# A change to a kernel

A Trainium2 kernel in raw Bass. Each change is traced through the code before it is run; then its result is given, and at the end why.

## The inputs

The reference program's inputs, by name, type and shape:

~~~text
x: float32 [4, 512, 256]
ctx_1024: float32 [4, 512, 256]
g_xattn: float32 [1]
g_ffn: float32 [1]
L0_ffn_gate_w: float32 [16, 256]
L0_ffn_up_w: float32 [16, 1024, 256]
L0_ffn_up_b: float32 [16, 1024]
L0_ffn_gw: float32 [16, 1024, 256]
L0_ffn_gb: float32 [16, 1024]
L0_ffn_down_w: float32 [16, 256, 1024]
L0_ffn_down_b: float32 [16, 256]
L0_ffn_sh_gate_w: float32 [512, 256]
L0_ffn_sh_up_w: float32 [512, 256]
L0_ffn_sh_down_w: float32 [256, 512]
~~~

## The kernel

This version passes the check below. Parts that the changes do not touch are left out, as marked.

~~~python
import concourse.bass as bass
from concourse import mybir
from contextlib import ExitStack
# ... lines 4 to 9 stand in the diff
B, S, D = 4, 512, 256
ST = S // P
NT = B * ST
KC = D // P
NK = 32
W = S // NK
CELL = W + 1
# ... lines 17 to 25 stand in the diff
E_, CAP, F = 16, 256, 1024
FT = F // P
SH = 512
SF = SH // P
NTOK = B * S
HROW = D + E_
SEG = 8
SEGT = NTOK // SEG
def prepare_distances(nc, h):
    ctx = ExitStack()
    with ctx:
        sb = lambda name, shape, dt=F32: ctx.enter_context(nc.sbuf_tensor(name, shape, dt))
        sem = lambda name: ctx.enter_context(nc.semaphore(name))
        X = h["X"]
        C = h["C"]
        ident = h["ident"]
        XN = sb("XN", [P, NT, D])
        CT = sb("CT", [P, KC, B, S])
        XT = sb("XT", [P, KC, B, S])
        XSQ = sb("XSQ", [P, KC, B, S])
        junk = sb("junkA", [P, D])
# ... lines 47 to 50 left out
        bbrow = sb("bbrow", [1, B, S])
        ones = sb("onesA", [P, P])
        d2 = sb("d2", [P, B, S])
# ... lines 54 to 57 left out
        pidx = sb("pidx", [P, 2], I32)
# ... lines 59 to 71 left out
        block = ctx.enter_context(nc.Block())
        dd = h["dd"]
        @block.sync
        def _(sp):
            sp.dma_start(C[:, :, :], h["ctx"].rearrange("b (t p) d -> p (b t) d", p=P)).then_inc(c_in, 16)
            sp.wait_ge(zero_ready, 1)
            sp.dma_start(dd[:, 0:PAD, :], zpad[:, :].rearrange("p (r c) -> p r c", c=CELL)).then_inc(pad_out, 16)
            sp.dma_start(dd[:, PAD + S:DROWS, :], zpad[:, :].rearrange("p (r c) -> p r c", c=CELL)).then_inc(pad_out, 16)
            for it in range(ST):
                sp.wait_ge(w_evA, 2 * (it + 1))
                sp.wait_ge(w_evD, 2 * (it + 1))
                sp.dma_start(dd[:, PAD + it * P:PAD + (it + 1) * P, :], dt_[it % 2][:, :, :]).then_inc(d_out[it % 2], 16)
            sp.wait_ge(d_out0, 32)
            sp.wait_ge(d_out1, 32)
            sp.wait_ge(pad_out, 32)
        @block.gpsimd
        def _(pool):
            nc.gpsimd.memset(ident[:, :], 0.0).then_inc(pch, 1)
            pool.wait_ge(pch, 1)
            nc.gpsimd.affine_select(out=ident[:, :], in_=ident[:, :], compare_op=ALU.not_equal, fill=1.0, base=0,
                                    pattern=[[-1, P]], channel_multiplier=1).then_inc(ident_ready, 1)
            nc.gpsimd.memset(ones[:, :], 1.0).then_inc(ones_ready, 1)
            nc.gpsimd.memset(zpad[:, :], 0.0).then_inc(zero_ready, 1)
            nc.gpsimd.iota(pidx[:, 0:1], pattern=[[0, 1]], base=0, channel_multiplier=1).then_inc(pidx_ready, 1)
        @block.scalar
        def _(act):
            act.dma_start(X[:, :, :], h["x"].rearrange("b (t p) d -> p (b t) d", p=P)).then_inc(x_in, 16)
            act.wait_ge(c_in, 16)
            for i in range(NT):
                nc.scalar.activation(junk[:, :], C[:, i, :], ACT.Square, accum_out=aa[:, i:i + 1]).then_inc(ach, 1)
# ... lines 102 to 104 left out
            for g in range(KC * B):
                act.wait_ge(c_T, g + 1)
                nc.scalar.activation(CT[:, g % KC, g // KC, :], bank[g % 4][:, :], ACT.Copy, scale=-2.0).then_inc(c_Te, 1)
# ... lines 108 to 110 left out
            for it in range(ST):
# ... lines 112 to 116 left out
                for g in (0, 2):
# ... lines 118 to 120 left out
                    nc.scalar.activation(dt_[it % 2][:, :, 1 + 4 * g:5 + 4 * g].rearrange("p i w -> p w i"),
                                         bank[g][:, :].rearrange("p (w i) -> p w i", w=4), ACT.Copy).then_inc(w_evA, 1)
        @block.vector
        def _(dve):
            n = [0]
            def link(ins):
                n[0] += 1
                ins.then_inc(vch, 1)
                dve.wait_ge(vch, n[0])
            nc.vector.memset(lnhalf[:, :], -0.6931471805599453)
            dve.wait_ge(pidx_ready, 1)
# ... lines 132 to 137 stand in the diff
                last = nc.vector.bn_stats(bnst[:, i, :], X[:, i, :])
            link(last)
            for i in range(NT):
                last = nc.vector.bn_aggr(mv[:, i, :], bnst[:, i, :])
            link(last)
            nc.vector.tensor_scalar(out=sd[:, 0, :], in0=mv[:, :, 1], scalar1=EPS, scalar2=None, op0=ALU.add).then_inc(var_ready, 1)
            dve.wait_ge(root_ready, 1)
            dve.wait_ge(var_ready, 1)
            link(nc.vector.reciprocal(sd[:, 2, :], sd[:, 1, :]))
            link(nc.vector.tensor_tensor(out=sd[:, 3, :], in0=sd[:, 0, :], in1=sd[:, 2, :], op=ALU.mult))
            link(nc.vector.tensor_tensor(out=sd[:, 2, :], in0=sd[:, 3, :], in1=sd[:, 1, :], op=ALU.add))
            link(nc.vector.tensor_scalar(out=sd[:, 3, :], in0=sd[:, 2, :], scalar1=0.5, scalar2=None, op0=ALU.mult))
            link(nc.vector.reciprocal(sd[:, 2, :], sd[:, 3, :]))
            for i in range(NT):
                nc.vector.tensor_scalar(out=XN[:, i, :], in0=X[:, i, :], scalar1=mv[:, i, 0:1], scalar2=sd[:, 2, i:i + 1],
                                        op0=ALU.subtract, op1=ALU.mult).then_inc(xn_ready, 1)
# ... lines 154 to 159 left out
            for it in range(ST):
                if it:
                    dve.wait_ge(w_T, 4 * it)
                for b in range(B):
                    dve.wait_ge(d_done, 4 * it + b + 1)
                    nc.vector.tensor_scalar(out=d2[:, b, :], in0=bank[4 + b][:, :], scalar1=aa[:, b * ST + it:b * ST + it + 1],
                                            scalar2=TINY, op0=ALU.add, op1=ALU.max).then_inc(d_evac, 1)
# ... lines 167 to 171 left out
                nc.vector.tensor_tensor(out=root[:, :, :], in0=root[:, :, :], in1=XSQ[:, 0, :, :], op=ALU.add).then_inc(newton, 1)
# ... lines 173 to 181 left out
        def _(pe):
# ... lines 183 to 191 left out
            for g in range(KC * B):
                pe.wait_ge(xn_ready, (g // KC + 1) * ST)
# ... lines 194 to 208 left out
            for it in range(ST):
# ... lines 210 to 220 left out
                rv = root[:, :, :].rearrange("p b (k w) -> p (b k) w", w=W)
                for w in range(W):
                    last = nc.tensor.transpose(bank[w // 4][:, (w % 4) * P:(w % 4 + 1) * P], rv[:, :, w], ident[:, :])
                    if w % 4 == 3:
                        last.then_inc(w_T, 1)
def accumulate_costs(nc, h):
    ctx = ExitStack()
# ... lines 228 to 493 stand in the diff
        sb = lambda name, shape, dt=F32: ctx.enter_context(nc.sbuf_tensor(name, shape, dt))
        sem = lambda name: ctx.enter_context(nc.semaphore(name))
        X, ident, ids = h["X"], h["ident"], h["ids"]
        H = sb("H", [P, NT, D])
        HT = sb("HT", [P, KC, NTOK])
        bnst = sb("bnstR", [P, NT, 6])
        mv = sb("mvR", [P, NT, 2])
        sd = sb("sdR", [P, 4, NT])
        gw = sb("gwR", [E_, D])
        gz = sb("gz", [P, KC, SEG, P])
        swn = sb("swn", [P, 2, SF, D])
        sdn = sb("sdn", [P, KC, SH])
        swT = sb("swT", [P, 2, KC, SH])
        sdT = sb("sdT", [P, SF, D])
        sil = sb("sil", [P, 2, 512])
        hid = sb("hid", [P, 2, SF, 512])
        sout = sb("sout", [P, 2, 2 * D])
        score = sb("score", [P, SEGT])
        scT = sb("scT", [P, 2, P])
        junk = sb("junkR", [P, SEGT])
        T = sb("T", [P, 8])
        bit = sb("bit", [P, 1], I32)
# ... lines 516 to 537 left out
        s_done, s_ready, c_ready, t_done = sem("s_doneR"), sem("s_readyR"), sem("c_readyR"), sem("t_doneR")
# ... lines 539 to 547 left out
        block = ctx.enter_context(nc.Block())
        @block.sync
        def _(sp):
            sp.dma_start(gw[:, :], h["gate_w"]).then_inc(gw_in, 16)
            sp.dma_start(swn[:, 0, :, :], h["sh_gate_w"].rearrange("(t p) d -> p t d", p=P)).then_inc(w_in, 16)
            sp.dma_start(swn[:, 1, :, :], h["sh_up_w"].rearrange("(t p) d -> p t d", p=P)).then_inc(w_in, 16)
            sp.dma_start(sdn[:, :, :], h["sh_down_w"].rearrange("(t p) f -> p t f", p=P)).then_inc(w_in, 16)
            sp.wait_ge(h_ready, NT)
            sp.dma_start(hx[:, 0:D].rearrange("(t p) d -> p t d", p=P), H[:, :, :]).then_inc(hx_out, 16)
            sp.wait_ge(scT_ready, 1)
            hv = hx[:, D:HROW].rearrange("(s f p) e -> p f s e", f=2, p=P)
            for f in range(2):
                sp.dma_start(hv[:, f, :, :], scT[:, f, :].rearrange("p (s e) -> p s e", e=E_)).then_inc(hx_out, 16)
            av = accum.rearrange("(t p) d -> p t d", p=P)
            for n in range(2 * B):
                sp.wait_ge(so_ready, n + 1)
                sp.dma_start(av[:, 2 * n:2 * n + 2, :], sout[:, n % 2, :].rearrange("p (t d) -> p t d", t=2)).then_inc(so_out[n % 2], 16)
            sp.wait_ge(hx_out, 48)
            for i in range(2):
                sp.wait_ge(so_out[i], 16 * B)
        @block.gpsimd
        def _(pool):
            nc.gpsimd.iota(iot[:, :], pattern=[[1, P]], base=0, channel_multiplier=0).then_inc(pch, 1)
            nc.gpsimd.iota(posi[:, 2, 0:1], pattern=[[0, 1]], base=0, channel_multiplier=1).then_inc(pch, 1)
            nc.gpsimd.memset(gz[:, :, :, :], 0.0).then_inc(pch, 1)
            nc.gpsimd.memset(zero[:, :], 0.0).then_inc(pch, 1)
            nc.gpsimd.iota(bit[:, :], pattern=[[0, 1]], base=1 << ROUNDS, channel_multiplier=0).then_inc(pch, 1)
            nc.gpsimd.memset(T[:, :], 0.0).then_inc(pch, 1)
        @block.scalar
        def _(act):
# ... lines 578 to 592 left out
            for g in range(6):
                act.wait_ge(sw_T, g + 1)
                dst = swT[:, g // 2, g % 2, :] if g < 4 else sdT[:, 2 * (g - 4):2 * (g - 4) + 2, :].rearrange("p f d -> p (f d)")
# ... lines 596 to 610 left out
        def _(dve):
            n = [0]
            def link(ins):
                n[0] += 1
                ins.then_inc(vch, 1)
                dve.wait_ge(vch, n[0])
# ... lines 617 to 652 left out
            with dve.Fori(0, ROUNDS) as r:
# ... lines 654 to 658 left out
                nc.vector.tensor_scalar(out=junk[:, :], in0=score[:, :], scalar1=T[:, 1:2], scalar2=0.0, op0=ALU.is_ge, op1=ALU.add,
                                        accum_out=cnt[:, 0:1]).then_inc(t_done, 1)
# ... lines 661 to 666 left out
            nc.vector.tensor_scalar(out=gt[:, :], in0=score[:, :], scalar1=T[:, 0:1], scalar2=0.0, op0=ALU.is_gt, op1=ALU.add,
                                    accum_out=cnt[:, 0:1])
            nc.vector.tensor_scalar(out=eq[:, :], in0=score[:, :], scalar1=T[:, 0:1], scalar2=0.0, op0=ALU.is_equal, op1=ALU.add,
                                    accum_out=cnt[:, 1:2]).then_inc(t_done, 1)
# ... lines 671 to 722 left out
        def _(pe):
# ... lines 724 to 773 left out
            for g in range(6):
                if g >= 2:
                    pe.wait_ge(sw_Te, g - 1)
                for t in range(4):
                    if g < 4:
                        src = swn[:, g // 2, t, (g % 2) * P:(g % 2 + 1) * P]
                    else:
                        src = sdn[:, t % 2, (2 * (g - 4) + t // 2) * P:(2 * (g - 4) + t // 2 + 1) * P]
# ... lines 782 to 806 left out
def run_experts(nc, h):
    ctx = ExitStack()
    with ctx:
        sb = lambda name, shape, dt=F32: ctx.enter_context(nc.sbuf_tensor(name, shape, dt))
        sem = lambda name: ctx.enter_context(nc.semaphore(name))
        two = lambda name: [sem(f"{name}{i}") for i in range(2)]
        ident, ids = h["ident"], h["ids"]
# ... lines 814 to 824 left out
        tr = [ctx.enter_context(nc.psum_tensor(f"tr{i}", [P, 512], F32)) for i in range(3)]
# ... lines 826 to 833 left out
        block = ctx.enter_context(nc.Block())
        NG = 13
        uses = [5, 4, 4]
        WU, WG, WD = 0, FT * D, 2 * FT * D
# ... lines 838 to 846 left out
        def _(sp):
            sp.dma_start(bn[:, 0, :], h["up_b"].rearrange("e (t p) -> (e t) p", p=P)).then_inc(bn_in, 16)
            sp.dma_start(bn[:, 1, :], h["gb"].rearrange("e (t p) -> (e t) p", p=P)).then_inc(bn_in, 16)
            def load(n, k):
                    e = n * 2 + k
                    sp.dma_start(wn[k][:, WU:WG].rearrange("p (o t d) -> p o t d", o=1, t=FT), up_w[:, one(e), :, :]).then_inc(w_in[k], 16)
                    sp.dma_start(wn[k][:, WG:WD].rearrange("p (o t d) -> p o t d", o=1, t=FT), gw[:, one(e), :, :]).then_inc(w_in[k], 16)
                    sp.dma_start(wn[k][:, WD:].rearrange("p (o t f) -> p o t f", o=1, t=KC), dw[:, one(e), :, :]).then_inc(w_in[k], 16)
                    sp.dma_start(db[k][:, :].rearrange("p (o d) -> p o d", o=1), dbv[:, one(e), :]).then_inc(w_in[k], 16)
            for k in range(2):
                load(0, k)
            with sp.Fori(1, PAIRS) as n:
                for k in range(2):
                    sp.wait_ge(tr_done[2], n * 8 + (4 * k - 4))
                    sp.wait_ge(ou[k], n)
                    load(n, k)
        @block.gpsimd
        def _(pool):
# ... lines 865 to 890 left out
        def sources(q, k):
            if q < 8:
                m, kc, hf = q // 4, (q % 4) // 2, q % 2
                base = (WU, WG)[m]
# ... lines 895 to 906 left out
        def _(pe):
# ... lines 908 to 955 left out
        def _(act):
            def take(n, k):
                for q in range(0, NG, 3):
                    act.wait_ge(tr_done[0], n * 10 + (k * 5 + q // 3 + 1))
                    ins = nc.scalar.activation(target(q, k), tr[0][:, :], ACT.Copy)
# ... lines 961 to 983 left out
        def _(dve):
# ... lines 985 to 989 left out
            def hidden(n, k, e):
                for ft in range(FT):
                    dve.wait_ge(s_rdy, n * (2 * FT) + (k * FT + ft + 1))
                    dve.wait_ge(u_done, n * (2 * FT) + (k * FT + ft + 1))
                    col = bass.ds(e * FT + ft, 1) if not isinstance(e, int) else slice(e * FT + ft, e * FT + ft + 1)
                    nc.vector.scalar_tensor_tensor(out=hid[:, ft, :], in0=ups[ft % 2][:, :], scalar=bT[:, 0, col], in1=sil[:, ft % 2, :],
                                                   op0=ALU.add, op1=ALU.mult).then_inc(h_rdy, 1)
            def output(n, k, e):
                dve.wait_ge(o_done, n * 2 + (k + 1))
                dve.wait_ge(so_free[k], n + 1)
                for f in range(2):
                    nc.vector.tensor_tensor(out=tmp[:, f, :], in0=ops[:, f, :], in1=db[k][:, :], op=ALU.add).then_inc(t_rdy, 1)
                dve.wait_ge(t_rdy, n * 4 + (2 * k + 2))
                for f in range(2):
                    col = bass.ds(e + D, 1) if not isinstance(e, int) else slice(e + D, e + D + 1)
# ... lines 1005 to 1022 left out
def finish(nc, h):
    ctx = ExitStack()
    with ctx:
        sem = lambda name: ctx.enter_context(nc.semaphore(name))
        X, tg = h["X"], h["tg"]
        acc = ctx.enter_context(nc.sbuf_tensor("accF", [P, NT, D], F32))
        acc_in = [sem(f"acc_inF{b}") for b in range(B)]
        sums, stored = sem("sumsF"), sem("storedF")
        block = ctx.enter_context(nc.Block())
        av = h["accum"].rearrange("(t p) d -> p t d", p=P)
        ov = h["out"].rearrange("b (t p) d -> p (b t) d", p=P)
        @block.sync
        def _(sp):
            for b in range(B):
                sp.dma_start(acc[:, b * ST:(b + 1) * ST, :], av[:, b * ST:(b + 1) * ST, :]).then_inc(acc_in[b], 16)
            for b in range(B):
                sp.wait_ge(sums, b + 1)
                sp.dma_start(ov[:, b * ST:(b + 1) * ST, :], X[:, b * ST:(b + 1) * ST, :]).then_inc(stored, 16)
            sp.wait_ge(stored, 16 * B)
        @block.vector
        def _(dve):
            for b in range(B):
                dve.wait_ge(acc_in[b], 16)
                r = slice(b * ST, (b + 1) * ST)
                nc.vector.scalar_tensor_tensor(out=X[:, r, :], in0=acc[:, r, :], scalar=tg[:, 1:2], in1=X[:, r, :],
                                               op0=ALU.mult, op1=ALU.add).then_inc(sums, 1)
def build(nc, x, ctx_rows, g_xattn, g_ffn, gate_w, up_w, up_b, gw, gb, down_w, down_b, sh_gate_w, sh_up_w, sh_down_w, out):
    dram = lambda name, shape, dt=F32: nc.dram_tensor(name, shape, dt, kind="Internal").ap()
# ... lines 1051 to 1057 stand in the diff
    with ctx:
# ... lines 1059 to 1065 stand in the diff
        h["ids"] = sb("ids", [P, 2 * E_], I32)
        with ExitStack() as attend:
# ... lines 1068 to 1074 stand in the diff
        route(nc, h)
        run_experts(nc, h)
        finish(nc, h)
_INS = ['x', 'ctx_1024', 'g_xattn', 'g_ffn', 'L0_ffn_gate_w', 'L0_ffn_up_w', 'L0_ffn_up_b', 'L0_ffn_gw', 'L0_ffn_gb',
        'L0_ffn_down_w', 'L0_ffn_down_b', 'L0_ffn_sh_gate_w', 'L0_ffn_sh_up_w', 'L0_ffn_sh_down_w']
_OUT = (B, S, D)
def kernel(**inputs):
    import numpy as np
# ... lines 1083 to 1094 left out
~~~

## The check

Each version is built for the chip and then run in the instruction-level simulator with its race detector on. The run must end, and the outputs must be finite and agree with the reference within bounds. A version can fail by a data race, a semaphore race, a deadlock, NaN or inf, wrong values, a read of memory that it has not written, or a refusal by the build. The simulator fills memory that was never written with NaN and refuses most reads of bytes that still belong to an earlier tile.

## Change 1, to the kernel above

~~~diff
--- before.py
+++ after.py
@@ -4,6 +4,7 @@
 F32 = mybir.dt.float32
 BF16 = mybir.dt.bfloat16
 I32 = mybir.dt.int32
+F16 = mybir.dt.float16
 ALU = mybir.AluOpType
 ACT = mybir.ActivationFunctionType
 P = 128
@@ -17,9 +18,9 @@
 PAD = 32
 STEPS = S + NK
 HALF = 16
-LOOPS = STEPS // (2 * HALF)
+RING = 2 * HALF
+CHUNKS = STEPS // RING
 DROWS = PAD + S + NK
-MROW = 2 * W + 4
 BIG = 1e30
 EPS = 1e-5
 TINY = 1e-18
@@ -132,6 +133,8 @@
             link(nc.vector.tensor_scalar(out=pidx[:, 1:2], in0=pidx[:, 0:1], scalar1=NK - 1, scalar2=None, op0=ALU.bitwise_and))
             link(nc.vector.tensor_scalar(out=bcol[:, 0:1], in0=pidx[:, 1:2], scalar1=0.0, scalar2=BIG, op0=ALU.is_equal, op1=ALU.mult))
             link(nc.vector.tensor_scalar(out=h["first_block"][:, :], in0=pidx[:, 1:2], scalar1=0.0, scalar2=None, op0=ALU.is_equal))
+            link(nc.vector.tensor_scalar(out=h["not_first"][:, :], in0=pidx[:, 1:2], scalar1=0.0, scalar2=None, op0=ALU.not_equal))
+            link(nc.vector.tensor_copy(h["block_id"][:, :], pidx[:, 1:2]))
             link(nc.vector.tensor_scalar(out=h["last_block"][:, :], in0=pidx[:, 1:2], scalar1=float(NK - 1), scalar2=None, op0=ALU.is_equal))
             dve.wait_ge(x_in, 16)
             for i in range(NT):
@@ -228,266 +231,308 @@
     with ctx:
         sb = lambda name, shape, dt=F32: ctx.enter_context(nc.sbuf_tensor(name, shape, dt))
         sem = lambda name: ctx.enter_context(nc.semaphore(name))
-        RING = 2 * HALF
         GR = 4
         dist = [sb(f"dist{i}", [P, HALF * CELL]) for i in range(2)]
         rows = sb("rowsB", [P, RING + 1, CELL])
         upper = sb("upper", [P, RING, CELL])
         left0 = sb("left0", [P, 1])
         isup = sb("isup", [P, GR, W])
-        mring = sb("mring", [P, RING, 3, W], BF16)
-        marks = h["marks"]
-        tch, last_kept = sem("tchB"), sem("last_kept")
+        points = [sb(f"points{i}", [P, W, 2, RING]) for i in range(2)]
+        column = [sb(f"column{i}", [P, W, 2, RING]) for i in range(2)]
+        leave = [sb(f"leave{i}", [P, W, RING + 1]) for i in range(2)]
+        exit_ = sb("exit", [P, W, RING + 1])
+        passed = sb("passed", [P, 2, RING])
+        dexit_ring = [sb(f"dexit_ring{i}", [P, RING]) for i in range(2)]
+        when = sb("when", [P, 2, STEPS])
+        when0 = sb("when0", [P, 2, STEPS])
+        tch, set_up = sem("tchB"), sem("set_upB")
         dist_in = [sem(f"dist_in{i}") for i in range(2)]
         rows_ready = [sem(f"rows_ready{i}") for i in range(2)]
-        marks_ready = [sem(f"marks_ready{i}") for i in range(2)]
-        marks_kept = [sem(f"marks_kept{i}") for i in range(2)]
+        points_ready, first_ready, column_ready = sem("points_ready"), sem("first_ready"), sem("column_ready")
+        leave_ready, leave_kept, exit_ready, exit_kept = sem("leave_ready"), sem("leave_kept"), sem("exit_ready"), sem("exit_kept")
+        dleave, dexit, steps = h["dleave"], h["dexit"], h["steps"]
         dd = h["dd"]
         skew = bass.AP(dd.tensor, dd.offset, [[NK * DROWS * CELL, B], [(DROWS - 1) * CELL, NK], [1, DROWS * CELL]])
         block = ctx.enter_context(nc.Block())
         @block.sync
         def _(sp):
-            with sp.Fori(0, LOOPS) as it:
+            with sp.Fori(0, CHUNKS) as c:
                 for hf in range(2):
-                    sp.wait_ge(rows_ready[hf], it + 1)
-                    sp.dma_start(dist[hf][:, :], skew[:, :, bass.ds((it * RING + (PAD + hf * HALF)) * CELL, HALF * CELL)])\
+                    sp.wait_ge(rows_ready[hf], c + 1)
+                    sp.dma_start(dist[hf][:, :], skew[:, :, bass.ds((c * RING + (PAD + hf * HALF)) * CELL, HALF * CELL)])\
                         .then_inc(dist_in[hf], 16)
-        @block.gpsimd
-        def _(pool):
-            nc.gpsimd.memset(marks[:, STEPS:, :, :], 0.0).then_inc(last_kept, 1)
-        def mark(g, part):
-            lo = g * GR
-            diag, up = rows[:, lo:lo + GR, 0:W], rows[:, lo:lo + GR, 1:CELL]
-            left, m = rows[:, lo + 1:lo + 1 + GR, 0:W], mring[:, lo:lo + GR, :, :]
-            if part == 0:
-                nc.vector.tensor_tensor(out=isup[:, :, :], in0=up, in1=diag, op=ALU.is_lt)
-            if part == 1:
-                nc.vector.tensor_tensor(out=m[:, :, 2, :], in0=left, in1=upper[:, lo:lo + GR, 1:CELL], op=ALU.is_lt)
-            if part == 2:
-                nc.vector.tensor_tensor(out=m[:, :, 1, :], in0=isup[:, :, :], in1=m[:, :, 2, :], op=ALU.is_gt)
-            if part == 3:
-                nc.vector.scalar_tensor_tensor(out=m[:, :, 0, :], in0=isup[:, :, :], scalar=0.5, in1=m[:, :, 2, :],
-                                               op0=ALU.is_lt, op1=ALU.is_gt)
         @block.vector
         def _(dve):
+            def mark(c_par, slot):
+                g, part = (slot // 8 - 1) % (RING // GR), slot % 8
+                lo = g * GR
+                pt = points[1 - c_par if slot < 8 else c_par]
+                diag, up, left = rows[:, lo:lo + GR, 0:W], rows[:, lo:lo + GR, 1:CELL], rows[:, lo + 1:lo + 1 + GR, 0:W]
+                out = lambda s: pt[:, :, s, lo:lo + GR].rearrange("p w t -> p t w")
+                if part == 0:
+                    nc.vector.tensor_tensor(out=isup[:, :, :], in0=up, in1=diag, op=ALU.is_lt)
+                if part == 1:
+                    nc.vector.tensor_tensor(out=out(0), in0=left, in1=upper[:, lo:lo + GR, 1:CELL], op=ALU.is_lt)
+                if part == 3:
+                    nc.vector.scalar_tensor_tensor(out=out(1), in0=isup[:, :, :], scalar=0.5, in1=out(0), op0=ALU.is_lt, op1=ALU.is_gt)
+            def leave_block(c, c_par, slot):
+                x = (slot - 8) % 64
+                pt = points[1 - c_par if slot >= 8 else c_par]
+                w, part = x // 4, x % 4
+                if x == 0:
+                    dve.wait_ge(exit_kept, c + 1)
+                    nc.vector.tensor_tensor(out=dexit_ring[c_par][:, :], in0=exit_[:, W - 1, 1:RING + 1], in1=exit_[:, W - 1, 0:RING], op=ALU.subtract)
+                    nc.vector.tensor_copy(exit_[:, 0:W - 1, 0], exit_[:, 0:W - 1, RING])
+                elif x == 2:
+                    dve.wait_ge(first_ready, c + 1)
+                    col = column[1 - c_par]
+                    nc.vector.tensor_tensor_scan(out=exit_[:, 0, 1:RING + 1], data0=col[:, 0, 0, :], data1=col[:, 0, 1, :],
+                                                 initial=exit_[:, 0, 0:1], op0=ALU.max, op1=ALU.max)
+                elif x == 5:
+                    nc.vector.tensor_copy(exit_[:, W - 1:W, 0], exit_[:, W - 1:W, RING])
+                elif w >= 1 and part == 0:
+                    src = exit_[:, w - 1, 1:RING + 1]
+                    nc.vector.tensor_tensor(out=passed[:, :, :], in0=pt[:, w, :, :],
+                                            in1=bass.AP(src.tensor, src.offset, [list(src.ap[0]), [-1, 2], [1, RING]]), op=ALU.mult)
+                elif w >= 1 and part == 2:
+                    nc.vector.tensor_tensor_scan(out=exit_[:, w, 1:RING + 1], data0=passed[:, 0, :], data1=passed[:, 1, :],
+                                                 initial=exit_[:, w, 0:1], op0=ALU.max, op1=ALU.max)
+            def leave_column(c, c_par, slot):
+                x = (slot - 17) % 64
+                new = 1 - c_par if slot >= 17 else c_par
+                if slot == 15:
+                    dve.wait_ge(leave_kept, c + 1)
+                    nc.vector.tensor_copy(leave[1 - c_par][:, :, 0], leave[c_par][:, :, RING])
+                if x % 4:
+                    return
+                if x == 0:
+                    dve.wait_ge(column_ready, c + 1)
+                w = x // 4
+                nc.vector.tensor_tensor_scan(out=leave[new][:, w, 1:RING + 1], data0=column[new][:, w, 0, :], data1=column[new][:, w, 1, :],
+                                             initial=leave[new][:, w, 0:1], op0=ALU.max, op1=ALU.max)
+            def aside(c, c_par, slot):
+                mark(c_par, slot)
+                if slot == 5:
+                    nc.vector.tensor_copy(rows[:, 0, :], rows[:, RING, :])
+                leave_block(c, c_par, slot)
+                leave_column(c, c_par, slot)
+            from_left = [(p - 1) % NK for p in range(NK)]
+            def chunk(c, c_par):
+                dve.sem_clear(tch)
+                for u in range(RING):
+                    hf = u // HALF
+                    cur, prev = rows[:, u + 1, :], rows[:, u if u else RING, :]
+                    shuffle = nc.vector.stream_shuffle(left0[:, :], prev[:, W:CELL], from_left)
+                    if u % HALF == 0:
+                        shuffle.then_inc(rows_ready[1 - hf], 1)
+                    if u == 3:
+                        shuffle.then_inc(points_ready, 1)
+                    if u == 5:
+                        shuffle.then_inc(exit_ready, 1)
+                    if u == 8:
+                        shuffle.then_inc(leave_ready, 1)
+                    nc.vector.tensor_tensor(out=upper[:, u, 1:CELL], in0=prev[:, 0:W], in1=prev[:, 1:CELL], op=ALU.min).then_inc(tch, 1)
+                    aside(c, c_par, 2 * u)
+                    if u % HALF == 0:
+                        dve.wait_ge(dist_in[hf], c * 16 + 16)
+                    dve.wait_ge(tch, 2 * u + 1)
+                    nc.vector.tensor_tensor_scan(out=cur, data0=upper[:, u, :], data1=dist[hf][:, (u % HALF) * CELL:(u % HALF + 1) * CELL],
+                                                 initial=left0[:, :], op0=ALU.min, op1=ALU.add).then_inc(tch, 1)
+                    aside(c, c_par, 2 * u + 1)
+                    dve.wait_ge(tch, 2 * u + 2)
             nc.vector.memset(rows[:, :, :], BIG)
+            for i in range(2):
+                nc.vector.memset(points[i][:, :, :, :], 0.0)
+                nc.vector.memset(leave[i][:, :, :], 0.0)
+            nc.vector.memset(exit_[:, :, :], 0.0)
             nc.vector.memset(upper[:, :, :], BIG).then_inc(tch, 1)
             dve.wait_ge(tch, 1)
             nc.vector.tensor_scalar(out=rows[:, RING, 0:1], in0=h["first_block"][:, :], scalar1=-BIG, scalar2=BIG,
                                     op0=ALU.mult, op1=ALU.add).then_inc(tch, 1)
             dve.wait_ge(tch, 2)
+            dve.wait_ge(set_up, 3)
             dve.sem_inc(rows_ready[0], 1)
-            from_left = [(p - 1) % NK for p in range(NK)]
-            with dve.Fori(0, LOOPS) as it:
-                dve.sem_clear(tch)
-                for u in range(RING):
-                    hf = u // HALF
-                    cur, prev = rows[:, u + 1, :], rows[:, u if u else RING, :]
-                    g = (u // GR - 1) % (RING // GR)
-                    shuffle = nc.vector.stream_shuffle(left0[:, :], prev[:, W:CELL], from_left)
-                    if u % HALF == 0:
-                        shuffle.then_inc(rows_ready[1 - hf], 1)
-                    if u % HALF == 2 * GR:
-                        shuffle.then_inc(marks_ready[1 - hf], 1)
-                    nc.vector.tensor_tensor(out=upper[:, u, 1:CELL], in0=prev[:, 0:W], in1=prev[:, 1:CELL], op=ALU.min).then_inc(tch, 1)
-                    if u % HALF == GR:
-                        dve.wait_ge(marks_kept[hf], it + 1)
-                    if u % GR in (0, 2):
-                        mark(g, (0, None, 3)[u % GR])
-                    if u % HALF == 0:
-                        dve.wait_ge(dist_in[hf], it * 16 + 16)
-                    dve.wait_ge(tch, 2 * u + 1)
-                    nc.vector.tensor_tensor_scan(out=cur, data0=upper[:, u, :], data1=dist[hf][:, (u % HALF) * CELL:(u % HALF + 1) * CELL],
-                                                 initial=left0[:, :], op0=ALU.min, op1=ALU.add).then_inc(tch, 1)
-                    if u % GR < 2:
-                        mark(g, 1 + u % GR)
-                    if u == 2:
-                        nc.vector.tensor_copy(rows[:, 0, :], rows[:, RING, :])
-                    dve.wait_ge(tch, 2 * u + 2)
-            for part in range(4):
-                mark(RING // GR - 1, part)
-                nc.vector.tensor_copy(left0[:, :], rows[:, 0, 0:1]).then_inc(tch, 1)
-                dve.wait_ge(tch, 2 * RING + part + 1)
-            nc.vector.tensor_copy(left0[:, :], rows[:, 0, 0:1]).then_inc(marks_ready[1], 1)
+            with dve.Fori(0, CHUNKS // 2) as n:
+                for c_par in range(2):
+                    chunk(n * 2 + c_par, c_par)
+            chunk(CHUNKS - 1, 0)
+            dve.sem_clear(tch)
+            n = 0
+            for c, slots in (CHUNKS, 64), (CHUNKS + 1, 14):
+                for slot in range(slots):
+                    if slot % 2 and slot % 4 == 3 and slot not in (3, 15):
+                        continue
+                    if c == CHUNKS:
+                        aside(c, c % 2, slot)
+                    else:
+                        if slot <= 8:
+                            leave_block(c, c % 2, slot)
+                        leave_column(c, c % 2, slot)
+                    n += 1
+                    nc.vector.tensor_copy(left0[:, :], upper[:, 0, 0:1]).then_inc(tch, 1)
+                    dve.wait_ge(tch, n)
+                    if (c, slot) == (CHUNKS, 4):
+                        dve.sem_inc(points_ready, 1)
+                    if slot == 8:
+                        dve.sem_inc(exit_ready, 1)
+                    if slot == 13:
+                        dve.sem_inc(leave_ready, 1)
         @block.scalar
         def _(act):
-            for hf in range(2):
-                act.sem_inc(marks_kept[hf], 1)
-            with act.Fori(0, LOOPS) as it:
-                for hf in range(2):
-                    act.wait_ge(marks_ready[hf], it + 1 + hf)
-                    nc.scalar.activation(marks[:, bass.ds(it * RING + hf * HALF, HALF), :, :].rearrange("p r m w -> p (r m w)"),
-                                         mring[:, hf * HALF:(hf + 1) * HALF, :, :].rearrange("p r m w -> p (r m w)"), ACT.Copy)\
-                        .then_inc(marks_kept[hf], 1)
+            act.sem_inc(exit_kept, 4)
+            with act.Fori(0, CHUNKS // 2) as n:
+                for c_par in range(2):
+                    act.wait_ge(exit_ready, n * 2 + (c_par + 3))
+                    nc.scalar.activation(dexit[:, bass.ds(n * (2 * RING) + c_par * RING, RING)], dexit_ring[c_par][:, :], ACT.Copy).then_inc(exit_kept, 1)
+            act.wait_ge(exit_ready, CHUNKS + 2)
+            nc.scalar.activation(dexit[:, (CHUNKS - 1) * RING:], dexit_ring[0][:, :], ACT.Copy).then_inc(exit_kept, 1)
+        @block.gpsimd
+        def _(pool):
+            nc.gpsimd.iota(steps[:, :], pattern=[[1, STEPS]], base=0, channel_multiplier=0,
+                           allow_small_or_imprecise_dtypes=True).then_inc(set_up, 1)
+            for i in range(2):
+                nc.gpsimd.memset(column[i][:, :, :, :], 0.0).then_inc(set_up, 1)
+            pool.wait_ge(set_up, 3)
+            nc.gpsimd.tensor_scalar(out=when[:, 0, :], in0=steps[:, :], scalar1=0.0, scalar2=None, op0=ALU.add).then_inc(set_up, 1)
+            nc.gpsimd.tensor_scalar(out=when[:, 1, :], in0=steps[:, :], scalar1=-0.75, scalar2=None, op0=ALU.add).then_inc(set_up, 1)
+            pool.wait_ge(set_up, 5)
+            nc.gpsimd.tensor_scalar(out=when0[:, :, :], in0=when[:, :, :], scalar1=h["not_first"][:, :], scalar2=None, op0=ALU.mult).then_inc(set_up, 1)
+            pool.wait_ge(set_up, 6)
+            pool.sem_inc(first_ready, 1)
+            pool.sem_inc(column_ready, 1)
+            pool.sem_inc(leave_kept, 2)
+            def entries(c, c_par):
+                pool.wait_ge(points_ready, c + 2)
+                at = lambda tab: tab[:, :, bass.ds(c * RING, RING)]
+                nc.gpsimd.tensor_tensor(out=column[c_par][:, 0, :, :], in0=points[c_par][:, 0, :, :], in1=at(when0), op=ALU.mult).then_inc(first_ready, 1)
+                nc.gpsimd.tensor_tensor(out=column[c_par][:, 1:W, :, :], in0=points[c_par][:, 1:W, :, :],
+                                        in1=at(when).unsqueeze(1).to_broadcast([P, W - 1, 2, RING]), op=ALU.mult).then_inc(column_ready, 1)
+            def keep(c, c_par):
+                pool.wait_ge(leave_ready, c + 3)
+                nc.gpsimd.tensor_tensor(out=dleave[:, :, bass.ds(c * RING + RING, RING)], in0=leave[c_par][:, :, 1:RING + 1],
+                                        in1=leave[c_par][:, :, 0:RING], op=ALU.subtract).then_inc(leave_kept, 1)
+            with pool.Fori(0, CHUNKS // 2) as n:
+                for c_par in range(2):
+                    entries(n * 2 + c_par, c_par)
+                    keep(n * 2 + (c_par - 1), 1 - c_par)
+            entries(CHUNKS - 1, 0)
+            keep(CHUNKS - 2, 1)
+            keep(CHUNKS - 1, 0)
 def trace_path(nc, h):
     ctx = ExitStack()
     with ctx:
         sb = lambda name, shape, dt=F32: ctx.enter_context(nc.sbuf_tensor(name, shape, dt))
         sem = lambda name: ctx.enter_context(nc.semaphore(name))
-        marks = h["marks"]
-        SLOT = HALF + 2
-        gives = [sb(f"gives{i}", [P, SLOT, MROW], BF16) for i in range(2)]
-        lefts = [sb(f"lefts{i}", [P, SLOT, MROW], BF16) for i in range(2)]
-        on = sb("on", [P, 2 * HALF, MROW], BF16)
-        given = sb("given", [P, MROW])
-        kz = sb("kz", [P, 2])
-        tch, ini = sem("tchC"), sem("iniC")
-        slot_ready = [sem(f"slot_ready{i}") for i in range(2)]
-        half_done = [sem(f"half_done{i}") for i in range(2)]
-        om_out = [sem(f"om_out{i}") for i in range(2)]
-        om = h["om"]
-        skew = bass.AP(om.tensor, om.offset, [[NK * DROWS * MROW, B], [(DROWS - 1) * MROW, NK], [1, DROWS * MROW]])
+        dleave, dexit, steps = h["dleave"], h["dexit"], h["steps"]
+        step1 = sb("step1", [P, STEPS])
+        junk = sb("junkC", [P, STEPS])
+        last, not_last = h["last_block"], sb("not_last", [P, 1])
+        entry = sb("entry", [P, 1])
+        found = sb("found", [P, 2])
+        at = sb("at", [P, W + 1])
+        ati = sb("ati", [P, W + 1], I32)
+        atf = sb("atf", [P, W + 1])
+        span = sb("span", [P, 2, W], F16)
+        tch, span_ready, span_out = sem("tchC"), sem("span_ready"), sem("span_out")
         block = ctx.enter_context(nc.Block())
-        def pairs(row, first, gap, n):
-            return bass.AP(row.tensor, row.offset + first, [list(row.ap[0]), [2, n], [gap, 2]])
-        def back(row):
-            return bass.AP(row.tensor, row.offset + 2 * W + 1, [list(row.ap[0]), [-1, 2 * W]])
         @block.vector
         def _(dve):
             n = [0]
             def link(ins):
                 n[0] += 1
-                ins.then_inc(ini, 1)
-                dve.wait_ge(ini, n[0])
-            nc.vector.tensor_scalar(out=kz[:, 0:1], in0=h["first_block"][:, :], scalar1=1.0, scalar2=None, op0=ALU.mult)
-            link(nc.vector.tensor_scalar(out=kz[:, 1:2], in0=h["first_block"][:, :], scalar1=-1.0, scalar2=1.0, op0=ALU.mult, op1=ALU.add))
-            for m, (s, op) in enumerate(((1, ALU.mult), (0, ALU.max), (1, ALU.mult))):
-                link(nc.vector.tensor_scalar(out=marks[:, 0:STEPS, m, 0], in0=marks[:, 0:STEPS, m, 0], scalar1=kz[:, s:s + 1],
-                                             scalar2=None, op0=op))
-            link(nc.vector.memset(marks[:, STEPS - 1, :, :], 0.0))
-            link(nc.vector.memset(marks[:, STEPS - 1:STEPS + 1, 1, W - 1:W], 1.0))
-            for i in range(2):
-                nc.vector.memset(gives[i][:, :, :], 0.0)
-                last = nc.vector.memset(lefts[i][:, :, :], 1.0)
-            nc.vector.memset(given[:, :], 0.0)
-            link(last)
-            link(nc.vector.memset(on[:, :, :], 0.0))
-            link(nc.vector.tensor_copy(on[:, 0, 2 * W:2 * W + 1], h["last_block"][:, :]))
-            last_init = n[0]
-            h["init_count"] = last_init
-            from_right = [(p + 1) % NK for p in range(NK)]
-            dve.sem_inc(half_done[1], 1)
-            with dve.Fori(0, LOOPS) as it:
+                ins.then_inc(tch, 1)
+                dve.wait_ge(tch, n[0])
+            def look(out, steps_, e, table):
+                link(nc.vector.scalar_tensor_tensor(out=junk[:, :], in0=steps_, scalar=e, in1=table, op0=ALU.is_le, op1=ALU.mult, accum_out=out))
+            nc.vector.memset(entry[:, :], float(STEPS - 1))
+            nc.vector.tensor_scalar(out=not_last[:, :], in0=last[:, :], scalar1=-1.0, scalar2=1.0, op0=ALU.mult, op1=ALU.add)
+            link(nc.vector.tensor_scalar(out=step1[:, :], in0=steps[:, :], scalar1=1.0, scalar2=None, op0=ALU.add))
+            look(found[:, 0:1], step1[:, :], entry[:, :], dexit[:, :])
+            link(nc.vector.tensor_scalar(out=dexit[:, :], in0=dexit[:, :], scalar1=not_last[:, :], scalar2=None, op0=ALU.mult))
+            link(nc.vector.scalar_tensor_tensor(out=dexit[:, 0:1], in0=found[:, 0:1], scalar=last[:, :], in1=dexit[:, 0:1], op0=ALU.mult, op1=ALU.add))
+            from_right = [min(k + 1, NK - 1) for k in range(NK)]
+            with dve.Fori(0, NK - 1) as _:
                 dve.sem_clear(tch)
-                k = 0
-                for u in reversed(range(2 * HALF)):
-                    hf, r = u // HALF, u % HALF
-                    cur, prev = on[:, u, :], on[:, (u + 1) % (2 * HALF), :]
-                    if r == HALF - 1:
-                        dve.wait_ge(slot_ready[hf], 3 * it + 3)
-                        dve.wait_ge(om_out[hf], 16 * it + 16)
-                        nc.vector.tensor_copy(kz[:, 0:1], kz[:, 1:2])
-                        nc.vector.stream_shuffle(gives[hf][:, 1:HALF + 1, 2 * W], gives[hf][:, 2:HALF + 2, 0], from_right)
-                        nc.vector.stream_shuffle(lefts[hf][:, 0:HALF, 2 * W + 1], lefts[hf][:, 1:HALF + 1, 1], from_right).then_inc(tch, 1)
-                        k += 1
-                        dve.wait_ge(tch, k)
-                    shuffle = nc.vector.stream_shuffle(cur[:, 2 * W + 2:2 * W + 3], prev[:, 2:3], from_right)
-                    if r == HALF - 1:
-                        shuffle.then_inc(half_done[1 - hf], 1)
-                    here = bass.AP(prev.tensor, prev.offset + 2, [list(prev.ap[0]), [2, W + 1], [0, 2]])
-                    nc.vector.tensor_tensor(out=pairs(given[:, :], 0, 3, W + 1), in0=pairs(gives[hf][:, r + 1, :], 0, 3, W + 1), in1=here,
-                                            op=ALU.mult).then_inc(tch, 1)
-                    k += 1
-                    dve.wait_ge(tch, k)
-                    nc.vector.tensor_tensor_scan(out=back(cur), data0=back(lefts[hf][:, r, :]), data1=back(given[:, :]),
-                                                 initial=cur[:, 2 * W + 2:2 * W + 3], op0=ALU.mult, op1=ALU.add).then_inc(tch, 1)
-                    k += 1
-                    dve.wait_ge(tch, k)
-            nc.vector.memset(given[:, :], 0.0).then_inc(half_done[0], 1)
-        @block.scalar
-        def _(act):
-            act.wait_ge(ini, 9)
-            with act.Fori(0, LOOPS) as it:
-                for hf in (1, 0):
-                    act.wait_ge(half_done[hf], it + 1)
-                    mk = marks[:, bass.ds((it * -(2 * HALF)) + ((LOOPS - 1) * 2 * HALF + hf * HALF), SLOT), :, :]
-                    nc.scalar.activation(gives[hf][:, :, 0:2 * W:2], mk[:, :, 0, :], ACT.Copy).then_inc(slot_ready[hf], 1)
-                    nc.scalar.activation(gives[hf][:, :, 3:2 * W + 3:2], mk[:, :, 1, :], ACT.Copy).then_inc(slot_ready[hf], 1)
-                    nc.scalar.activation(lefts[hf][:, :, 1:2 * W + 1:2], mk[:, :, 2, :], ACT.Copy).then_inc(slot_ready[hf], 1)
+                nc.vector.stream_shuffle(entry[:, :], found[:, 0:1], from_right).then_inc(tch, 1)
+                dve.wait_ge(tch, 1)
+                nc.vector.scalar_tensor_tensor(out=junk[:, :], in0=step1[:, :], scalar=entry[:, :], in1=dexit[:, :], op0=ALU.is_le,
+                                               op1=ALU.mult, accum_out=found[:, 0:1]).then_inc(tch, 1)
+                dve.wait_ge(tch, 2)
+            dve.sem_clear(tch)
+            n[0] = 0
+            link(nc.vector.tensor_scalar(out=entry[:, :], in0=entry[:, :], scalar1=not_last[:, :], scalar2=None, op0=ALU.mult))
+            link(nc.vector.scalar_tensor_tensor(out=entry[:, :], in0=last[:, :], scalar=float(STEPS - 1), in1=entry[:, :], op0=ALU.mult, op1=ALU.add))
+            link(nc.vector.tensor_scalar(out=at[:, W:W + 1], in0=entry[:, :], scalar1=-1.0, scalar2=None, op0=ALU.add))
+            for w in reversed(range(W)):
+                look(at[:, w:w + 1], steps[:, :], at[:, w + 1:w + 2], dleave[:, w, RING:])
+            link(nc.vector.tensor_copy(ati[:, :], at[:, :]))
+            link(nc.vector.tensor_copy(atf[:, :], ati[:, :]))
+            link(nc.vector.tensor_tensor(out=at[:, :], in0=at[:, :], in1=atf[:, :], op=ALU.subtract))
+            link(nc.vector.scalar_tensor_tensor(out=at[:, :], in0=at[:, :], scalar=4.0, in1=atf[:, :], op0=ALU.mult, op1=ALU.add))
+            nc.vector.tensor_scalar(out=span[:, 0, :], in0=at[:, 0:W], scalar1=h["block_id"][:, :], scalar2=None, op0=ALU.subtract)
+            nc.vector.tensor_scalar(out=span[:, 1, :], in0=atf[:, 1:W + 1], scalar1=h["block_id"][:, :], scalar2=None, op0=ALU.subtract)\
+                .then_inc(span_ready, 1)
         @block.sync
         def _(sp):
-            for hf in range(2):
-                sp.sem_inc(om_out[hf], 16)
-            with sp.Fori(0, LOOPS) as it:
-                for hf in (1, 0):
-                    sp.wait_ge(half_done[hf], it + 2)
-                    sp.dma_start(skew[:, :, bass.ds(it * -(2 * HALF * MROW) + (PAD + (LOOPS - 1) * 2 * HALF + hf * HALF) * MROW, HALF * MROW)],
-                                 on[:, hf * HALF:(hf + 1) * HALF, :].rearrange("p r c -> p (r c)")).then_inc(om_out[hf], 16)
-            for hf in range(2):
-                sp.wait_ge(om_out[hf], 16 * LOOPS + 16)
+            sp.wait_ge(span_ready, 1)
+            sp.dma_start(h["spans"].rearrange("s p w -> p s w"), span[:, :, :]).then_inc(span_out, 16)
+            sp.wait_ge(span_out, 16)
 def align(nc, h):
     ctx = ExitStack()
     with ctx:
         sb = lambda name, shape, dt=F32: ctx.enter_context(nc.sbuf_tensor(name, shape, dt))
         sem = lambda name: ctx.enter_context(nc.semaphore(name))
         X, C = h["X"], h["C"]
-        rows = [sb(f"rows{i}", [P, P, MROW], BF16) for i in range(2)]
+        span = sb("spanD", [P, 2, B * S], F16)
+        begun = sb("begun", [P, 2, B * S], F16)
         path = sb("path", [P, ST, B * S])
-        identb = h["identb"]
+        row = sb("row_id", [P, ST])
         g = sb("gD", [P, 2])
         tg = h["tg"]
-        tp = [ctx.enter_context(nc.psum_tensor(f"pD{i}", [P, 8 * P], BF16)) for i in range(4)]
-        acc = [ctx.enter_context(nc.psum_tensor(f"aD{i}", [P, 2 * D], F32)) for i in range(4)]
-        rows_in = [sem(f"rows_in{i}") for i in range(2)]
-        ib, t_done, evA, evD, g_in, tg_ready = sem("ib"), sem("t_doneD"), sem("evAD"), sem("evDD"), sem("g_in"), sem("tg_ready")
-        sums, x1_ready = sem("sums"), sem("x1_ready")
+        acc = [ctx.enter_context(nc.psum_tensor(f"aD{i}", [P, 2 * D], F32)) for i in range(8)]
+        span_in, row_ready, g_in, tg_ready = sem("span_in"), sem("row_ready"), sem("g_in"), sem("tg_ready")
+        begun_ready, path_ready, sums = sem("begun_ready"), sem("path_ready"), sem("sums")
         block = ctx.enter_context(nc.Block())
         @block.sync
         def _(sp):
+            sv = h["spans"].rearrange("s p w -> (s p w)")
+            sp.dma_start(span[:, :, :].rearrange("p s j -> p (s j)"), bass.AP(sv.tensor, sv.offset, [[0, P], [1, 2 * B * S]])).then_inc(span_in, 16)
             sp.dma_start(g[:, 0:1], bass.AP(h["g_xattn"].tensor, h["g_xattn"].offset, [[0, P], [1, 1]])).then_inc(g_in, 16)
             sp.dma_start(g[:, 1:2], bass.AP(h["g_ffn"].tensor, h["g_ffn"].offset, [[0, P], [1, 1]])).then_inc(g_in, 16)
-            for it in range(ST):
-                if it >= 2:
-                    sp.wait_ge(t_done, 2 * (it - 1))
-                sp.dma_start(rows[it % 2][:, :, :], h["om"][:, PAD + it * P:PAD + (it + 1) * P, :]).then_inc(rows_in[it % 2], 16)
-        @block.tensor
-        def _(pe):
-            pe.wait_ge(ib, 1)
-            for it in range(ST):
-                pe.wait_ge(rows_in[it % 2], 16 * (it // 2 + 1))
-                for half in range(2):
-                    n = 2 * it + half
-                    if n >= 4:
-                        pe.wait_ge((evA, evD)[half], n // 2 - 1)
-                    for w in range(8):
-                        last = nc.tensor.transpose(tp[n % 4][:, w * P:(w + 1) * P], rows[it % 2][:, :, 2 * (8 * half + w) + 2], identb[:, :])
-                    last.then_inc(t_done, 1)
-            pe.wait_ge(evA, ST)
-            pe.wait_ge(evD, ST)
-            for b in range(B):
-                for jp in range(2):
-                    n = 2 * b + jp
-                    if n >= 4:
-                        pe.wait_ge(x1_ready, 2 * (n - 3))
-                    for j in range(2):
-                        jt = 2 * jp + j
-                        for it in range(ST):
-                            last = nc.tensor.matmul(acc[n % 4][:, j * D:(j + 1) * D], path[:, it, b * S + jt * P:b * S + (jt + 1) * P],
-                                                    C[:, b * ST + it, :], start=(it == 0), stop=(it == ST - 1))
-                    last.then_inc(sums, 1)
-        def evacuate(eng, n):
-            it, half = n // 2, n % 2
-            dst = path[:, it, :].rearrange("p (k w) -> p w k", w=W)[:, 8 * half:8 * half + 8, :]
-            return eng(dst, tp[n % 4][:, :].rearrange("p (w k) -> p w k", w=8))
+        @block.gpsimd
+        def _(pool):
+            nc.gpsimd.iota(row[:, :], pattern=[[P, ST]], base=0, channel_multiplier=1, allow_small_or_imprecise_dtypes=True).then_inc(row_ready, 1)
         @block.scalar
         def _(act):
             act.wait_ge(g_in, 32)
             nc.scalar.activation(tg[:, :], g[:, :], ACT.Tanh).then_inc(tg_ready, 1)
-            for it in range(ST):
-                act.wait_ge(t_done, 2 * it + 1)
-                evacuate(lambda o, i: nc.scalar.activation(o, i, ACT.Copy), 2 * it).then_inc(evA, 1)
         @block.vector
         def _(dve):
-            nc.vector.tensor_copy(identb[:, :], h["ident"][:, :]).then_inc(ib, 1)
+            dve.wait_ge(row_ready, 1)
+            dve.wait_ge(span_in, 16)
             for it in range(ST):
-                dve.wait_ge(t_done, 2 * it + 2)
-                evacuate(nc.vector.tensor_copy, 2 * it + 1).then_inc(evD, 1)
+                nc.vector.tensor_scalar(out=begun[:, it % 2, :], in0=span[:, 0, :], scalar1=row[:, it:it + 1], scalar2=None, op0=ALU.is_le).then_inc(begun_ready, 1)
+                dve.wait_ge(begun_ready, it + 1)
+                nc.vector.scalar_tensor_tensor(out=path[:, it, :], in0=span[:, 1, :], scalar=row[:, it:it + 1], in1=begun[:, it % 2, :],
+                                               op0=ALU.is_ge, op1=ALU.mult).then_inc(path_ready, 1)
             dve.wait_ge(tg_ready, 1)
             for n in range(2 * B):
                 dve.wait_ge(sums, n + 1)
                 for j in range(2):
-                    nc.vector.scalar_tensor_tensor(out=X[:, 2 * n + j, :], in0=acc[n % 4][:, j * D:(j + 1) * D], scalar=tg[:, 0:1],
-                                                   in1=X[:, 2 * n + j, :], op0=ALU.mult, op1=ALU.add).then_inc(x1_ready, 1)
+                    nc.vector.scalar_tensor_tensor(out=X[:, 2 * n + j, :], in0=acc[n][:, j * D:(j + 1) * D], scalar=tg[:, 0:1],
+                                                   in1=X[:, 2 * n + j, :], op0=ALU.mult, op1=ALU.add)
+        @block.tensor
+        def _(pe):
+            for n in range(2 * B):
+                b, jp = n // 2, n % 2
+                for j in range(2):
+                    jt = 2 * jp + j
+                    for it in range(ST):
+                        if n == 0 and j == 0:
+                            pe.wait_ge(path_ready, it + 1)
+                        last = nc.tensor.matmul(acc[n][:, j * D:(j + 1) * D], path[:, it, b * S + jt * P:b * S + (jt + 1) * P],
+                                                C[:, b * ST + it, :], start=(it == 0), stop=(it == ST - 1))
+                last.then_inc(sums, 1)
 def route(nc, h):
     ctx = ExitStack()
     with ctx:
@@ -1051,7 +1096,7 @@
     h = dict(x=x, ctx=ctx_rows, g_xattn=g_xattn, g_ffn=g_ffn, gate_w=gate_w, up_w=up_w, up_b=up_b, gw=gw, gb=gb, down_w=down_w,
              down_b=down_b, sh_gate_w=sh_gate_w, sh_up_w=sh_up_w, sh_down_w=sh_down_w, out=out)
     h["dd"] = dram("distances", (P, DROWS, CELL))
-    h["om"] = dram("on_path", (P, DROWS, MROW), BF16)
+    h["spans"] = dram("spans", (2, P, W), F16)
     h["hx"] = dram("token_rows", (NTOK, HROW))
     h["accum"] = dram("ffn_sum", (NTOK, D))
     ctx = ExitStack()
@@ -1059,7 +1104,8 @@
         sb = lambda name, shape, dt=F32: ctx.enter_context(nc.sbuf_tensor(name, shape, dt))
         h["X"] = sb("X", [P, NT, D])
         h["ident"] = sb("ident", [P, P])
-        h["identb"] = sb("identb", [P, P], BF16)
+        h["block_id"] = sb("block_id", [P, 1])
+        h["not_first"] = sb("not_first", [P, 1])
         h["first_block"] = sb("first_block", [P, 1])
         h["last_block"] = sb("last_block", [P, 1])
         h["tg"] = sb("tg", [P, 2])
@@ -1068,7 +1114,9 @@
             h["C"] = attend.enter_context(nc.sbuf_tensor("C", [P, NT, D], F32))
             prepare_distances(nc, h)
             with ExitStack() as walk:
-                h["marks"] = walk.enter_context(nc.sbuf_tensor("marks", [P, STEPS + 2, 3, W], BF16))
+                h["dleave"] = walk.enter_context(nc.sbuf_tensor("dleave", [P, W, RING + STEPS], F32))
+                h["dexit"] = walk.enter_context(nc.sbuf_tensor("dexit", [P, STEPS], F32))
+                h["steps"] = walk.enter_context(nc.sbuf_tensor("steps", [P, STEPS], F32))
                 accumulate_costs(nc, h)
                 trace_path(nc, h)
             align(nc, h)
~~~

### Trace

1. The diff in order.
 - Constants: F16 added, LOOPS becomes RING=32 and CHUNKS=544/32=17, MROW removed.
 - prepare_distances: writes `not_first` and `block_id`.
 - accumulate_costs: `marks`/`mring` replaced by `points`, `column`, `leave`, `exit_`, `passed`, `dexit_ring`, `when`, `when0`, and results `dleave`, `dexit`, `steps`. Semaphores become points_ready, first_ready, column_ready, leave_ready/kept, exit_ready/kept, set_up.
 - trace_path: masked sums instead of a backward walk, giving `spans` in DRAM.
 - align: `path` by comparisons, eight accumulators, PE transposes gone.
 - build: new DRAM and SBUF handles, `identb` and `om` gone.

2. Same-engine visibility in `chunk`. `aside(2u)` sits before the scan that raises tch to 2u+2. `aside(2u+1)` is covered by the next `upper` and `wait_ge(tch, 2u+3)`. A result is therefore usable two slots later, not one. In `mark`, part 0 to 3 is 3 slots and part 1 to 3 is 2. The row 0 copy is slot 5, first read at slot 8. All satisfied.

3. exit chain.
 - Slot 8 copies column 0, and slot 10 scans w=0. Slot 12 forms `passed` for w=1, and slot 14 scans it. Each gap is 2.
 - w=13 scans at slot 62. w=14 uses slots 0 and 2 of the next chunk, w=15 slots 4 and 6, and slot 8 reads `exit_[:, W - 1, ...]`.
 - Slot 13 copies the last column's start after slot 8 has read the old one.
 - Points parity: slot>=8 reads `points[1 - c_par]`, completed at slot 3. Slot<8 reads `points[c_par]`, not overwritten until slot 9, and the last read is slot 4.

4. Can the pool still read points when DVE overwrites them? Chunk c writes `points[c_par]` at slot 9, last used by `entries(c-2)`. In chunk c-1, slot 17 waited column_ready >= c, that is the initial 1 plus entries 0..c-2. The earlier first_ready wait covers the w=0 half. Ordered.

5. Column reuse: `entries(c)` waits points_ready >= c+2, reached at chunk c+1, u=3. Column of chunk c-2 is last read at chunk c slot 13 (w=15). The u=3 shuffle completes after it, so no conflict exists.

6. leave: chunk j is scanned at slots 17..61 (w 0..11) of chunk j+1 and 1,5,9,13 of chunk j+2. u=8 raises leave_ready to j+3, the value `keep(j)` waits for. Slot 15 of chunk c needs keep(c-3); leave_kept = 2+(c-3)+2 = c+1, matching. The first `keep` has c=-1 and writes dleave 0:32, the spare RING columns. The last has c=16 and writes 544:576, exactly the end.

7. dexit: chunk c slot 8 fills `dexit_ring[c_par]` for chunk c-2. Scalar waits j+3, fired at chunk j+2, u=5. Reuse needs chunk c-4 kept: 4+(c-3)=c+1. It matches.

8. Deadlock, first trips: entries(0) needs points_ready 2 (chunk 1, u=3), before DVE waits first_ready 2 at slot 10. keep(-1) needs leave_ready 2 (chunk 1, u=8), and DVE needs kept 3 only at chunk 2 slot 15. A middle trip shifts every number alike.
 - Tail: points_ready 18 at slot 4 frees entries(16), giving first_ready and column_ready 18, both awaited in c=17. kept >= 18 is keep(14), released by leave_ready 17.
 - c=17 and 18 raise exit_ready and leave_ready to 18 and 19. Scalar's 19 and pool's 19 are met. Skipped slots are 3 mod 4, which hold neither leave work nor needed marks; 3 and 15 are kept. No cycle.

9. Semaphore clears: each chunk ends at `wait_ge(tch, 64)` before `sem_clear`, and the trace_path loop ends at 2. `set_up` reaches 3, and the pool itself waits 3 before adding more, so the DVE wait at 3 has one meaning.

10. Start-up data. Chunk 0 slots 1 and 3 mark initial BIG rows, setting ones in `points[1]`. Does this pollute? The products use `exit_`=0 and `column[1]`=0, so zeros result. Later chunks rewrite all 8 groups. Inactive steps s<k give diagonal values at most s-0.75, below the entry value k at row 0.

11. Recurrence: flags are left and diagonal, up meaning inherit. Entry codes are s (left) and s-0.75 (diagonal), which are multiples of 0.25 below 544 and exact in fp32. Backpointer paths do not cross, so the running max equals the inherited value. `step1 <= entry` picks step s-1 for left and s-2 for diagonal, matching the one-step skew. The last block starts at 543, so step 542, row 511. The first block's `when0` is 0, giving row 0.

12. trace_path loop: the last block's `dexit` is reduced to its found value in element 0, so it stays fixed. Each of 31 trips fixes one more block, down to block 0. Then at[W]=entry-1 and 16 lookups follow. A diagonal gives an integer plus 0.25, which converts to the lower integer under either rounding. `atf` is the end row, and 4 times the fraction adds 1 for the begin row. Values under 544 are exact in F16.

13. Does `scalar_tensor_tensor(... op1=ALU.mult, accum_out=...)` sum? The tensor_scalar calls carry `op1=ALU.add` with their accumulator; this form names no reduction. The Trainium skill does not say. The telescoped differences need a sum, so this is a remaining risk, not a shown fault.

14. Spans: flattened (s p w) gives s*2048 + (b*32+k)*16 + w, which is column b*S+j. The store is awaited by `span_out`. The load broadcasts with partition step 0 and is awaited by `span_in`.

15. align: `begun[it % 2]` is rewritten at it=2 after the wait for begun_ready 2, whose instruction follows the it=0 reader. PE waits path_ready 1..4 in n=0, j=0. Eight [P,512] fp32 tiles are eight banks. The j=1 start clears bits in the bank, but j=0 is already finished; the PSUM page of the Trainium skill says only bits are cleared, not data. DVE reads bank n after sums n+1 while PE is in later banks. The removed x1_ready wait guarded bank reuse, which is gone.

16. Operands: pool touches SBUF only. The negative-step view `[-1, 2]` stays inside 0..32 of its own column. `to_broadcast` has three free dims. Space: walk tensors about 41 KB, accumulate tensors about 38 KB, X and C 32 KB, far below the limit. `not_first` is written in the previous block and allocated before it.

17. Weighing: every ring count, first trip and drain matches. The riskiest new access is DVE rewriting `points[c_par]` while the pool may read it, closed by `dve.wait_ge(column_ready, c + 1)` one chunk earlier. The open doubts are the accumulator form and the negative intermediate in keep(-1). Neither shows a failure in the printed lines, so the forecast is that the version should pass.

Verdict before the run: it passes the check (chance of passing: 80 in 100).

### Result

The version passed the check.

## Why change 1 passed

A near version read memory that it had not written, or went out of bounds:

~~~text
RuntimeError: Attempt to read data for sbuf tensor column0 (id: 46) accessed memory that's potentially conflicting with
  - XSQ (line 38, 
~~~

From that version to this one (the hunks that bear on the fault; 5 others are left out):

~~~diff
--- before.py
+++ after.py
@@ -298,13 +300,15 @@
             def leave_column(c, c_par, slot):
                 x = (slot - 17) % 64
-                new, old = (1 - c_par, c_par) if slot >= 17 else (c_par, 1 - c_par)
+                new = 1 - c_par if slot >= 17 else c_par
+                if slot == 15:
+                    dve.wait_ge(leave_kept, c + 1)
+                    nc.vector.tensor_copy(leave[1 - c_par][:, :, 0], leave[c_par][:, :, RING])
                 if x % 4:
                     return
                 if x == 0:
                     dve.wait_ge(column_ready, c + 1)
-                    dve.wait_ge(leave_kept, c + 1)
                 w = x // 4
-                nc.vector.tensor_tensor_scan(out=leave[new][:, w, :], data0=column[new][:, w, 0, :], data1=column[new][:, w, 1, :],
-                                             initial=leave[old][:, w, RING - 1:RING], op0=ALU.max, op1=ALU.max)
+                nc.vector.tensor_tensor_scan(out=leave[new][:, w, 1:RING + 1], data0=column[new][:, w, 0, :], data1=column[new][:, w, 1, :],
+                                             initial=leave[new][:, w, 0:1], op0=ALU.max, op1=ALU.max)
             def aside(c, c_par, slot):
                 mark(c_par, slot)
@@ -347,5 +351,5 @@
                                     op0=ALU.mult, op1=ALU.add).then_inc(tch, 1)
             dve.wait_ge(tch, 2)
-            dve.wait_ge(set_up, 4)
+            dve.wait_ge(set_up, 3)
             dve.sem_inc(rows_ready[0], 1)
             with dve.Fori(0, CHUNKS // 2) as n:
@@ -389,11 +391,12 @@
             nc.gpsimd.iota(steps[:, :], pattern=[[1, STEPS]], base=0, channel_multiplier=0,
                            allow_small_or_imprecise_dtypes=True).then_inc(set_up, 1)
-            nc.gpsimd.memset(column[1][:, :, :, :], 0.0).then_inc(set_up, 1)
-            pool.wait_ge(set_up, 2)
+            for i in range(2):
+                nc.gpsimd.memset(column[i][:, :, :, :], 0.0).then_inc(set_up, 1)
+            pool.wait_ge(set_up, 3)
             nc.gpsimd.tensor_scalar(out=when[:, 0, :], in0=steps[:, :], scalar1=0.0, scalar2=None, op0=ALU.add).then_inc(set_up, 1)
             nc.gpsimd.tensor_scalar(out=when[:, 1, :], in0=steps[:, :], scalar1=-0.75, scalar2=None, op0=ALU.add).then_inc(set_up, 1)
-            pool.wait_ge(set_up, 4)
+            pool.wait_ge(set_up, 5)
             nc.gpsimd.tensor_scalar(out=when0[:, :, :], in0=when[:, :, :], scalar1=h["not_first"][:, :], scalar2=None, op0=ALU.mult).then_inc(set_up, 1)
-            pool.wait_ge(set_up, 5)
+            pool.wait_ge(set_up, 6)
             pool.sem_inc(first_ready, 1)
             pool.sem_inc(column_ready, 1)
~~~

The easiest place to break is the first chunk's read of `column[0]`. At chunk 0 slot 1, `x = (1 - 17) % 64 = 48`, so w=12, and `new` is `c_par` = 0. The scan reads `column[new][:, w, 0, :]`, and slots 5, 9 and 13 do the same for w=13, 14 and 15. `entries(0, 0)` is the first to put real data there, and it waits for `points_ready` 2, which chunk 1 raises at u=3.

The passing version zeroes both buffers in `for i in range(2): nc.gpsimd.memset(column[i]...)`. The iota and the two memsets bring `set_up` to 3, and DVE holds at `dve.wait_ge(set_up, 3)` before its first chunk. The pool adds more only after its own wait for 3.

The near version zeroed only `column[1]`, and its `dve.wait_ge(set_up, 4)` counted other work. Its message names a read of `column0` whose bytes still belonged to `XSQ`, a tensor of the earlier stage. The reader is likely the slot 1 scan; the message as printed does not name the instruction. The deciding rule, that the simulator refuses most reads of bytes that still belong to an earlier tile, comes from the check and the message. The order comes from the code.

The trace in hindsight. The forecast was right. Steps 4 to 8 decided it: the ring, start and drain counts recount correctly, for example kept = 2+16 = 18 through `keep(14)`, and exit_ready reaching 19. Step 9 holds the line that matters, `set_up` at 3, but as a question of semaphore meaning. Step 10 treats start-up data through `column[1]` alone and omits the chunk 0 reads of `column[0]` at slots 1, 5, 9 and 13, so the access that broke the near version was not traced. Step 17 therefore names another access as riskiest. The pass settles, for build and simulator, the accumulating form in step 13 and the `keep(-1)` offset in step 17; a chip run was not run.

To carry over. When a walk is turned into a pipeline over alternating buffers, list for chunk 0 every slot that reads each parity, the slots finishing earlier chunks included, and find the initial write and the wait that covers each one.
